# A change to a kernel

A Trainium2 kernel in raw Bass. Each change is traced through the code before it is run; then its result is given, and at the end why.

## The inputs

From the reference program:

~~~python
kernel_name = 'mk_flamingo_gated_d1_seqx_r4_21e41c'
~~~

The reference program's inputs, by name, type and shape:

~~~text
x: float32 [8, 256, 512]
ctx_2048: float32 [8, 256, 512]
g_xattn: float32 [1]
g_ffn: float32 [1]
L0_ffn_norm_w: float32 [512]
L0_ffn_gate_w: float32 [16, 512]
L0_ffn_gate_b: float32 [16]
L0_ffn_w1: float32 [16, 1024, 512]
L0_ffn_b1: float32 [16, 1024]
L0_ffn_w2: float32 [16, 512, 512]
L0_ffn_b2: float32 [16, 512]
~~~

## The kernel

This version passes the check below. Parts that the changes do not touch are left out, as marked.

~~~python
from contextlib import ExitStack
import concourse.bass as bass
from concourse import mybir
ALU = mybir.AluOpType
ACT = mybir.ActivationFunctionType
AX = mybir.AxisListType
F32 = mybir.dt.float32
F32R = mybir.dt.float32r
I32 = mybir.dt.int32
U32 = mybir.dt.uint32
P = 128
TOPK = 4
LIMIT = 7.0
ALPHA = 1.702
EPS = 1e-5
DMA = 16
PIECE = 1024
def gated_attention_moe(nc, x, ctx_k, ctx_v, gates_in, norm_w, gate_wt, gate_b, w_cat, b_cat, out):
    T, H = x.shape
    B = ctx_v.shape[0]
    S = T // B
    E = gate_b.shape[0]
    I = H
    J = S // P
    KT = H // P
    WCOLS = w_cat.shape[2]
    W1COLS = KT * 2 * I
    NP1 = W1COLS // PIECE
    NPW = WCOLS // PIECE
    BPE = T // P
    CAP = E * BPE
    MAXB = T * TOPK // P + E
    MAXG = MAXB + 4
    PAIRS = J * TOPK
    t_rows = nc.dram_tensor("t_rows", [T + P, H], F32, kind="Internal").ap()
    list_rows = nc.dram_tensor("list_rows", [P * CAP, 2], F32, kind="Internal").ap()
    with ExitStack() as ctx:
        def sb(name, shape, dt=F32, stack=ctx):
            return stack.enter_context(nc.sbuf_tensor(name, shape, dt))
        def sem(name):
            return ctx.enter_context(nc.semaphore(name))
# ... lines 42 to 59 left out
        raw = sb("raw", [P, WCOLS])
        w_hi = [sb("w_hi_even", [P, WCOLS], F32R), None]
        w_lo = [sb("w_lo_even", [P, WCOLS], F32R), None]
        bias = sb("bias", [P, 2, 3 * H])
        a = ExitStack()
        x_sb = sb("x_sb", [P, 4, J, H], F32, a)
# ... lines 66 to 71 left out
        base = sb("base", [P, J, H], F32, a)
# ... lines 73 to 109 left out
        w_hi[1] = sb("w_hi_odd", [P, WCOLS], F32R)
        w_lo[1] = sb("w_lo_odd", [P, WCOLS], F32R)
# ... lines 112 to 117 left out
        xt_hi = sb("xt_hi", [P, KT, P], F32R)
        xt_lo = sb("xt_lo", [P, KT, P], F32R)
# ... lines 120 to 127 left out
        ht_hi = sb("ht_hi", [P, KT, P], F32R)
        ht_lo = sb("ht_lo", [P, KT, P], F32R)
        y_sb = sb("y_sb", [P, H])
        y_out = sb("y_out", [P, H])
        ps = [ctx.enter_context(nc.psum_tensor(f"bank{i}", [P, 512], F32)) for i in range(7)]
        ps_s, ps_o, ps_t, ps_r = ps[0:2], ps[2:4], ps[4:6], ps[6]
        ps_a, ps_b, ps_y = ps[0], ps[1], ps[6]
        ps_x_hi, ps_x_lo = ps[2][:].bitcast(F32R), ps[3][:].bitcast(F32R)
        ps_h_hi, ps_h_lo = ps[4][:].bitcast(F32R), ps[5][:].bitcast(F32R)
# ... lines 137 to 147 left out
        x_in, k_in, v_in = sem("x_in"), sem("k_in"), sem("v_in")
# ... lines 149 to 164 left out
        pool_gate = sem("pool_gate")
        raw_in = [sem(f"raw_in{k}") for k in range(NPW)]
        bias_in = sem("bias_in")
        hi1_ready, hi2_ready = sem("hi1_ready"), sem("hi2_ready")
        lo1_ready, lo2_ready = sem("lo1_ready"), sem("lo2_ready")
        gathered = sem("gathered")
        xs_hi_ready, xs_lo_ready = sem("xs_hi_ready"), sem("xs_lo_ready")
        xt_mm, xt_hi_ready, xt_lo_ready = sem("xt_mm"), sem("xt_hi_ready"), sem("xt_lo_ready")
        a_mm, b_mm, a_read, b_read = sem("a_mm"), sem("b_mm"), sem("a_read"), sem("b_read")
        m_ready, sg_ready, hid_ready = sem("m_ready"), sem("sg_ready"), sem("hid_ready")
        hid_hi_ready, hid_lo_ready = sem("hid_hi_ready"), sem("hid_lo_ready")
        ht_mm, ht_hi_ready, ht_lo_ready = sem("ht_mm"), sem("ht_hi_ready"), sem("ht_lo_ready")
        y_mm, y_ready, yo_ready = sem("y_mm"), sem("y_ready"), sem("yo_ready")
        add_args, added = sem("add_args"), sem("added")
        x_v = x.rearrange("(b j p) h -> b p j h", j=J, p=P)
# ... lines 180 to 182 left out
        t_v = t_rows[0:T, :].rearrange("(b j p) h -> b p j h", j=J, p=P)
        def wait_past(eng, s, value):
            if not isinstance(value, int) or value > 0:
                eng.wait_ge(s, value)
        def at(view, b):
            return view[bass.ds(b, 1)].squeeze(0) if not isinstance(b, int) else view[b]
        def over_experts(eng, block, own=None):
            def inner(e, parity, start, end):
                with eng.If(start < end):
                    with eng.Fori(start, end) as before:
                        block(e, parity, before + 1, before, False)
            def expert(e, parity):
                before = eng.value_load(last_block[0:1, bass.ds(e - 1, 1)], min_val=0, max_val=MAXB)
                end = eng.value_load(last_block[0:1, bass.ds(e, 1)], min_val=0, max_val=MAXB)
                block(e, parity, before + 1, before, True)
                inner(e, parity, before + 1, end)
            end = eng.value_load(last_block[0:1, 0:1], min_val=0, max_val=MAXB)
            block(0, 0, 0, None, True)
            inner(0, 0, 0, end)
            with eng.Fori(1, E - 1, 2) as e:
                expert(e, 1)
# ... lines 204 to 208 left out
        def _(sp):
            for dst, src in ((gate_in_sb[:], gates_in.partition_broadcast(P)),
# ... lines 211 to 213 left out
                sp.dma_start(dst, src).then_inc(const_in, DMA)
            def load_raw(e, pieces):
                for k in pieces:
                    c = slice(k * PIECE, (k + 1) * PIECE)
                    sp.dma_start(raw[:, c], w_cat[bass.ds(e, 1), :, c].squeeze(0)).then_inc(raw_in[k], DMA)
            def load_bias(e, parity):
                sp.dma_start(bias[:, parity, :], b_cat[bass.ds(e, 1), :].squeeze(0).partition_broadcast(P)
                             ).then_inc(bias_in, DMA)
            def stage_a(b):
                if isinstance(b, int) and b == 0:
                    sp.dma_start(x_sb[:, 0], at(x_v, 0)).then_inc(x_in, DMA)
                    sp.dma_start(k_sb[:], at(k_v, 0)).then_inc(k_in, DMA)
                    sp.dma_start(v_sb[:], at(v_v, 0)).then_inc(v_in, DMA)
                    sp.wait_ge(x_in, DMA)
                    sp.dma_start(x_sb[:, 1], at(x_v, 1)).then_inc(x_in, DMA)
                    sp.wait_ge(pads_ready, 1)
                    sp.dma_start(list_rows.rearrange("(p c) w -> p c w", p=P), pads[:]).then_inc(pads_out, DMA)
                    sp.wait_ge(dve_const, 1)
# ... lines 232 to 234 left out
                    load_raw(0, range(NPW))
            def loads(b, x_too=True):
                if x_too:
                    sp.wait_ge(x_in, DMA * (b + 2))
                    sp.dma_start(x_sb[:, bass.ds((b + 2) % 4, 1)].squeeze(1), at(x_v, b + 2)).then_inc(x_in, DMA)
                sp.wait_ge(s_mm[KT - 1], b + 1)
                sp.dma_start(k_sb[:], at(k_v, b + 1)).then_inc(k_in, DMA)
                sp.wait_ge(o_mm[J - 1], b + 1)
                sp.dma_start(v_sb[:], at(v_v, b + 1)).then_inc(v_in, DMA)
            def stores(b):
                sp.wait_ge(base_ready, b + 1)
                sp.dma_start(at(out_v, b), base[:]).then_inc(base_out, DMA)
                sp.wait_ge(t_ready, b + 1)
                sp.dma_start(at(t_v, b), t_sb[:]).then_inc(t_out, DMA)
            stage_a(0)
            loads(0)
            with sp.Fori(0, B - 3) as b:
                stores(b)
                loads(b + 1)
            stores(B - 3)
            loads(B - 2, x_too=False)
            stores(B - 2)
            stores(B - 1)
            sp.wait_ge(list_out, DMA * PAIRS * B)
            sp.dma_start(lists[:, 0:CAP, :], list_rows.rearrange("(p c) w -> p c w", p=P)).then_inc(list_in, DMA)
            sp.wait_ge(table_ready, 1)
            load_bias(1, 1)
            sp.wait_ge(hi1_ready, 1)
            sp.wait_ge(lo1_ready, 1)
            load_raw(1, range(NP1))
            sp.wait_ge(hi2_ready, 1)
            sp.wait_ge(lo2_ready, 1)
            load_raw(1, range(NP1, NPW))
            def expert_loads(e, parity, last_prev):
                sp.wait_ge(y_ready, last_prev + 2)
                load_bias(e + 1, 1 - parity)
            def raw_loads(e):
                sp.wait_ge(hi1_ready, e + 2)
                sp.wait_ge(lo1_ready, e + 2)
                load_raw(e + 2, range(NP1))
                sp.wait_ge(hi2_ready, e + 2)
                sp.wait_ge(lo2_ready, e + 2)
                load_raw(e + 2, range(NP1, NPW))
            raw_loads(0)
            with sp.Fori(1, E - 3, 2) as e:
                for k, parity in ((0, 1), (1, 0)):
# ... lines 281 to 290 left out
        def _(pool):
# ... lines 292 to 321 left out
            def gather(g):
                if isinstance(g, int) and g == 0:
                    c = column(0)
                else:
                    c = column(g)
                    wait_past(pool, gathered, DMA * g)
                    pool.sem_inc(pool_gate, 1)
                pool.tensor_copy(gather_idx[:], lists[:, bass.ds(c, 1), 0]).then_inc(pool_own, 1)
                if not (isinstance(g, int) and g == 0):
                    wait_past(pool, xs_hi_ready, g)
                    wait_past(pool, xs_lo_ready, g)
                pool.wait_ge(pool_own, g + 1)
                pool.sem_inc(pool_gate, 1)
                pool.indirect_dma_start(
                    out=xg[:], out_offset=None, in_=t_rows,
                    in_offset=bass.IndirectOffsetOnAxis(ap=gather_idx[:], axis=0)).then_inc(gathered, DMA)
            def add_rows(g):
# ... lines 339 to 341 left out
                pool.tensor_copy(add_idx[:], lists[:, bass.ds(c, 1), 0])
                pool.tensor_copy(add_gate[:], lists[:, bass.ds(c, 1), 1]).then_inc(add_args, 1)
                pool.wait_ge(add_args, g + 1)
                pool.wait_ge(yo_ready, g + 2)
                pool.sem_inc(pool_gate, 1)
                pool.indirect_dma_start(
                    out=out, out_offset=bass.IndirectOffsetOnAxis(ap=add_idx[:], axis=0),
                    in_=y_out[:], in_offset=None, compute_op=ALU.add).then_inc(added, DMA)
            pool.tensor_copy(add_idx[:], pad_i[:]).then_inc(spare_ready, 1)
            pool.wait_ge(spare_ready, 1)
            pool.indirect_dma_start(
                out=out, out_offset=bass.IndirectOffsetOnAxis(ap=add_idx[:], axis=0),
                in_=zeros[:], in_offset=None, compute_op=ALU.add).then_inc(added, DMA)
            gather(0)
            gather(1)
            def block(e, parity, g, before, first):
                gather(g + 2)
                if before is not None:
                    add_rows(before)
            last = over_experts(pool, block)
            add_rows(last)
            pool.wait_ge(added, DMA * (last + 2))
            pool.wait_ge(gathered, DMA * (last + 3))
        @block_.scalar
        def _(act):
            act.wait_ge(const_in, 4 * DMA)
            act.activation(tanh_g[:], gate_in_sb[:], ACT.Tanh).then_inc(tanh_ready, 1)
            act.wait_ge(ident_ready, 1)
            act.activation(ident_r[:], ident[:], ACT.Copy).then_inc(ident_r_ready, 1)
            def roots(r):
                act.wait_ge(radicand_ready, r + 1)
                act.activation(root[:], radicand[:], ACT.Sqrt).then_inc(root_ready, 1)
            def sigmoids(b, ns):
                for n in ns:
                    act.wait_ge(s_mm[n], b + 1)
                    if n == 0:
                        wait_past(act, o_mm[J - 1], b)
                    act.activation(score[:, n, :], ps_s[n % 2][:], ACT.Sigmoid, scale=float(S) ** -0.5
                                   ).then_inc(s_sig[n], 1)
            def turned_out(b):
                act.wait_ge(tt_mm, b + 1)
                wait_past(act, logit_mm, b)
                for j in range(J):
                    ins = act.activation(t_t[:, j].rearrange("p k t -> p (k t)"), ps_t[j][:], ACT.Copy)
                ins.then_inc(tt_ready, 1)
            def gate_sigmoid(b):
                act.wait_ge(diff_ready, b + 1)
                act.activation(sig[:], diff[:], ACT.Sigmoid).then_inc(sig_ready, 1)
            roots(0)
            roots(1)
            sigmoids(0, range(KT))
            def round_(b):
                sigmoids(b, range(0, 2))
                roots(b + 1)
                sigmoids(b, range(2, KT))
                turned_out(b - 1)
                gate_sigmoid(b - 1)
            round_(1)
            with act.Fori(2, B) as b:
                round_(b)
            roots(B + 1)
            turned_out(B - 1)
            gate_sigmoid(B - 1)
            def split_hi(e, parity, k):
                c = slice(k * PIECE, (k + 1) * PIECE)
                act.wait_ge(raw_in[k], DMA * (e + 1))
                ins = act.activation(w_hi[parity][:, c], raw[:, c], ACT.Copy)
                if k == NP1 - 1:
                    ins.then_inc(hi1_ready, 1)
                if k == NPW - 1:
                    ins.then_inc(hi2_ready, 1)
            for k in range(NPW):
                split_hi(0, 0, k)
            act.wait_ge(table_ready, 1)
            def rows_hi(g):
                act.wait_ge(gathered, DMA * (g + 1))
                wait_past(act, xt_mm, g)
                act.activation(xs_hi[:], xg[:], ACT.Copy).then_inc(xs_hi_ready, 1)
            def rows_turned(g):
                act.wait_ge(xt_mm, g + 1)
                wait_past(act, b_mm, g)
                act.activation(xt_hi[:].rearrange("p k t -> p (k t)"), ps_x_hi, ACT.Copy).then_inc(xt_hi_ready, 1)
            act.sem_inc(ht_hi_ready, 1)
            act.sem_inc(yo_ready, 1)
            rows_hi(0)
            rows_turned(0)
            def hidden_turned(g):
                act.wait_ge(ht_mm, g + 1)
                act.activation(ht_hi[:].rearrange("p k t -> p (k t)"), ps_h_hi, ACT.Copy).then_inc(ht_hi_ready, 1)
            def scale_rows(g):
                act.wait_ge(y_ready, g + 2)
                act.wait_ge(add_args, g + 1)
                act.wait_ge(added, DMA * (g + 1))
                act.activation(y_out[:], y_sb[:], ACT.Copy, scale=add_gate[:, 0:1]).then_inc(yo_ready, 1)
            def block(e, parity, g, before, first):
                nxt = first and not (isinstance(e, int) and e == E - 1)
                rows_hi(g + 1)
                if nxt:
                    if before is not None:
                        act.wait_ge(b_mm, before + 1)
                    split_hi(e + 1, 1 - parity, 0)
                if before is not None:
                    hidden_turned(before)
                act.wait_ge(m_ready, g + 1)
                act.activation(up_s[:], up_m[:], ACT.Sigmoid, scale=ALPHA).then_inc(sg_ready, 1)
                if nxt:
                    for k in range(1, 3):
                        split_hi(e + 1, 1 - parity, k)
                rows_turned(g + 1)
                if nxt:
                    split_hi(e + 1, 1 - parity, 3)
                act.wait_ge(hid_ready, g + 1)
                act.activation(hid_hi[:], hid[:], ACT.Copy).then_inc(hid_hi_ready, 1)
                if before is not None:
                    scale_rows(before)
                if nxt:
                    if before is not None:
                        act.wait_ge(y_mm, before + 1)
                    for k in range(NP1, NPW):
                        split_hi(e + 1, 1 - parity, k)
            last = over_experts(act, block)
            hidden_turned(last)
            scale_rows(last)
        @block_.vector
        def _(dve):
            class Own:
                def __init__(self):
                    self.base, self.k = 0, 0
                def next_round(self, base):
                    self.base, self.k = base, 0
            own = Own()
            def link(ins, gate=False):
                own.k += 1
                ins.then_inc(vec, 1)
                dve.wait_ge(vec, own.base + own.k)
                if gate:
                    dve.sem_inc(dve_gate, 1)
# ... lines 479 to 501 left out
            def q_stats(b):
                dve.wait_ge(x_in, DMA * (b + 1))
                norm_stats(0, lambda j: x_of(b, j))
            def radicands():
                dve.tensor_scalar(radicand[:, 0, :], mv[:, 0, :, 1], EPS, None, ALU.add)
                link(dve.tensor_scalar(radicand[:, 1, :], mv[:, 1, :, 1], EPS, None, ALU.add))
                dve.scalar_tensor_tensor(out=radicand[:, 2, :], in0=radicand[:, 1, :], scalar=EPS,
                                         in1=mv[:, 1, :, 1], op0=ALU.mult, op1=ALU.add).then_inc(radicand_ready, 1)
            def inverses(r):
                dve.wait_ge(root_ready, r + 1)
                link(dve.reciprocal(inverse[:], root[:]))
                link(dve.tensor_tensor(rrms[:], inverse[:, 2, :], root[:, 1, :], ALU.mult))
            def q_rows(b):
                wait_past(dve, s_mm[KT - 1], b)
                for j in range(J):
                    ins = dve.tensor_scalar(q[:, j, :], x_of(b, j), mv[:, 0, j, 0:1], inverse[:, 0, j:j + 1],
                                            ALU.subtract, ALU.mult)
                ins.then_inc(q_ready, 1)
            def attended(b):
                for j in range(J):
                    dve.wait_ge(o_mm[j], b + 1)
                    ins = dve.scalar_tensor_tensor(out=x1[:, j, :], in0=ps_o[j][:], scalar=tanh_g[:, 0:1],
                                                   in1=x_of(b, j), op0=ALU.mult, op1=ALU.add)
                link(ins)
                dve.sem_inc(x1_ready, 1)
                norm_stats(1, lambda j: x1[:, j, :])
            def token_rows(b):
                for j in range(J):
                    ins = dve.tensor_scalar(z[:, j, :], x1[:, j, :], mv[:, 1, j, 0:1], inverse[:, 1, j:j + 1],
                                            ALU.subtract, ALU.mult)
                link(ins)
                wait_past(dve, t_out, DMA * b)
                wait_past(dve, tt_mm, b)
                for j in range(J):
                    ins = dve.scalar_tensor_tensor(out=t_sb[:, j, :], in0=z[:, j, :], scalar=rrms[:, j:j + 1],
                                                   in1=norm_w_bc[:], op0=ALU.mult, op1=ALU.mult)
                ins.then_inc(t_ready, 1)
                wait_past(dve, base_out, DMA * b)
                for j in range(J):
                    ins = dve.scalar_tensor_tensor(out=base[:, j, :], in0=z[:, j, :], scalar=tanh_g[:, 1:2],
                                                   in1=x1[:, j, :], op0=ALU.mult, op1=ALU.add)
                ins.then_inc(base_ready, 1)
# ... lines 544 to 592 left out
                        link(ins)
                ins.then_inc(carry_ready, 1)
            dve.wait_ge(tanh_ready, 1)
            link(dve.memset(mv[:], 1.0))
            dve.sem_inc(carry_ready, 1)
            for b in range(2):
                q_stats(b)
                radicands()
                inverses(b)
                q_rows(b)
            attended(0)
            q_stats(2)
            radicands()
            inverses(2)
            token_rows(0)
            q_rows(2)
            choose(0)
            start = own.base + own.k
            def round_(b, ahead):
                attended(b - 1)
                if ahead:
                    q_stats(b + 1)
                radicands()
                enter(b - 2)
                inverses(b + 1)
                token_rows(b - 1)
                if ahead:
                    q_rows(b + 1)
                choose(b - 1)
            links = 28
            round_(2, True)
            with dve.Fori(3, B - 1) as b:
                own.next_round(dve.snap(b * links + (start - 2 * links)))
                round_(b, True)
                assert own.k == links, own.k
            own.next_round(start + (B - 3) * links)
            round_(B - 1, False)
            round_(B, False)
            enter(B - 1)
            dve.wait_ge(count_mm, 1)
            link(dve.tensor_scalar(n_f[:], ps_r[:, 0:E], float(P - 1), None, ALU.add))
# ... lines 634 to 644 left out
            link(dve.tensor_reduce(col_g[:], passed[:, :, 0:E - 1], AX.X, ALU.add))
            link(dve.tensor_tensor(col_g[:], col_g[:], iota_g[:], ALU.add))
            dve.tensor_copy(block_col[:], col_g[:]).then_inc(table_ready, 1)
            def split_lo(e, parity, k):
                c = slice(k * PIECE, (k + 1) * PIECE)
                dve.wait_ge(raw_in[k], DMA * (e + 1))
                dve.wait_ge((hi1_ready, hi2_ready)[k >= NP1], e + 1)
                ins = dve.tensor_tensor(w_lo[parity][:, c], raw[:, c], w_hi[parity][:, c].bitcast(F32), ALU.subtract)
                if k == NP1 - 1:
                    ins.then_inc(lo1_ready, 1)
                if k == NPW - 1:
                    ins.then_inc(lo2_ready, 1)
            for k in range(NPW):
                split_lo(0, 0, k)
            dve.wait_ge(table_ready, 1)
            start_b = own.base + own.k
            links_b = 3
            def rows_lo(g):
                dve.wait_ge(xs_hi_ready, g + 1)
                dve.tensor_tensor(xs_lo[:], xg[:], xs_hi[:].bitcast(F32), ALU.subtract).then_inc(xs_lo_ready, 1)
            def rows_turned(g):
                dve.wait_ge(xt_mm, g + 1)
                wait_past(dve, b_mm, g)
                dve.tensor_copy(xt_lo[:].rearrange("p k t -> p (k t)"), ps_x_lo).then_inc(xt_lo_ready, 1)
            dve.sem_inc(ht_lo_ready, 1)
            dve.sem_inc(y_ready, 1)
            rows_lo(0)
            rows_turned(0)
            def hidden_turned(g):
                dve.wait_ge(ht_mm, g + 1)
                dve.tensor_copy(ht_lo[:].rearrange("p k t -> p (k t)"), ps_h_lo).then_inc(ht_lo_ready, 1)
            def out_rows(g, parity):
                dve.wait_ge(y_mm, g + 1)
                dve.wait_ge(yo_ready, g + 1)
                dve.tensor_tensor(y_sb[:], ps_y[:], bias[:, parity, 2 * I:], ALU.add).then_inc(y_ready, 1)
            def block(e, parity, g, before, first):
                nxt = first and not (isinstance(e, int) and e == E - 1)
                own.next_round(start_b if before is None else dve.snap(g * links_b + start_b))
                if first:
                    dve.wait_ge(bias_in, DMA * (e + 1))
                rows_lo(g + 1)
                dve.wait_ge(a_mm, g + 1)
                link(dve.tensor_tensor(up_a[:], ps_a[:], bias[:, parity, 0:I], ALU.add))
                dve.tensor_scalar(up_m[:], up_a[:], LIMIT, None, ALU.min).then_inc(m_ready, 1)
                if before is not None:
                    hidden_turned(before)
                if nxt:
                    split_lo(e + 1, 1 - parity, 0)
                dve.wait_ge(b_mm, g + 1)
                link(dve.tensor_tensor(up_b[:], ps_b[:], bias[:, parity, I:2 * I], ALU.add))
                link(dve.tensor_scalar(up_b[:], up_b[:], LIMIT, -LIMIT, ALU.min, ALU.max))
                dve.scalar_tensor_tensor(out=up_u[:], in0=up_b[:], scalar=1.0, in1=up_m[:],
                                         op0=ALU.add, op1=ALU.mult).then_inc(b_read, 1)
                rows_turned(g + 1)
                if nxt:
                    split_lo(e + 1, 1 - parity, 1)
                dve.wait_ge(sg_ready, g + 1)
                dve.wait_ge(b_read, g + 1)
                dve.tensor_tensor(hid[:], up_u[:], up_s[:], ALU.mult).then_inc(hid_ready, 1)
                if before is not None:
                    out_rows(before, 1 - parity if first else parity)
                dve.wait_ge(hid_hi_ready, g + 1)
                dve.tensor_tensor(hid_lo[:], hid[:], hid_hi[:].bitcast(F32), ALU.subtract).then_inc(hid_lo_ready, 1)
                if nxt:
                    for k in range(2, NPW):
                        split_lo(e + 1, 1 - parity, k)
            last = over_experts(dve, block)
            hidden_turned(last)
            out_rows(last, (E - 1) % 2)
        @block_.tensor
        def _(pe):
# ... lines 716 to 719 left out
            pe.wait_ge(pool_const, 3)
            def scores(b, ns):
                for n in ns:
                    if n == 0:
                        pe.wait_ge(q_ready, b + 1)
                        pe.wait_ge(k_in, DMA * (b + 1))
                    wait_past(pe, s_sig[(n + 2) % KT], b + 1 if n >= 2 else b)
                    for j in range(J):
                        ins = pe.matmul(ps_s[n % 2][:], q[:, j, n * P:(n + 1) * P], k_sb[:, j, :],
                                        start=j == 0, stop=j == J - 1)
                    ins.then_inc(s_mm[n], 1)
            def attend(b, j):
                if j == 0:
                    pe.wait_ge(v_in, DMA * (b + 1))
                    wait_past(pe, x1_ready, b)
                for n in range(KT):
                    pe.wait_ge(s_sig[n], b + 1)
                    ins = pe.matmul(ps_o[j][:], v_sb[:, n, j * P:(j + 1) * P], score[:, n, :],
                                    start=n == 0, stop=n == KT - 1)
                ins.then_inc(o_mm[j], 1)
# ... lines 740 to 764 left out
            scores(0, range(KT))
            attend(0, 0)
            attend(0, 1)
            def round_(b, with_ranks=True):
                scores(b, range(0, 2))
                if with_ranks:
                    ranks(b - 2)
                scores(b, range(2, 4))
                turn_t(b - 1)
                attend(b, 0)
                if with_ranks:
                    pe.wait_ge(entry_ready, b - 1)
                router(b - 1)
                attend(b, 1)
            round_(1, False)
            with pe.Fori(2, B) as b:
                round_(b)
# ... lines 782 to 787 left out
            pe.wait_ge(carry_ready, B + 1)
            pe.matmul(ps_r[:, 0:E], ones[:], carry[:], start=True, stop=True).then_inc(count_mm, 1)
            pe.wait_ge(table_ready, 1)
            def turn(dst_hi, dst_lo, src_hi, src_lo):
                for dst, src in ((dst_hi, src_hi), (dst_lo, src_lo)):
                    for k in range(KT):
                        c = slice(k * P, (k + 1) * P)
                        ins = pe.transpose(dst[:, c], src[:, c], ident_r[:])
                return ins
            def turn_rows(g):
                pe.wait_ge(xs_hi_ready, g + 1)
                pe.wait_ge(xs_lo_ready, g + 1)
                wait_past(pe, xt_hi_ready, g)
                wait_past(pe, xt_lo_ready, g)
                turn(ps_x_hi, ps_x_lo, xs_hi, xs_lo).then_inc(xt_mm, 1)
            def turn_hidden(g):
                pe.wait_ge(hid_hi_ready, g + 1)
                pe.wait_ge(hid_lo_ready, g + 1)
                pe.wait_ge(ht_hi_ready, g + 1)
                pe.wait_ge(ht_lo_ready, g + 1)
                turn(ps_h_hi, ps_h_lo, hid_hi, hid_lo).then_inc(ht_mm, 1)
            def product(dst, hi, lo, wh, wl, col, step):
                n = 0
                for k in range(KT):
                    c = slice(col + k * step, col + k * step + 512)
                    for lhs, rhs in ((hi, wh), (hi, wl), (lo, wh)):
                        ins = pe.matmul(dst[:], lhs[:, k, :], rhs[:, c], start=n == 0, stop=n == 3 * KT - 1)
                        n += 1
                return ins
            def down(g, parity):
                pe.wait_ge(ht_hi_ready, g + 2)
                pe.wait_ge(ht_lo_ready, g + 2)
                pe.wait_ge(y_ready, g + 1)
                product(ps_y, ht_hi, ht_lo, w_hi[parity], w_lo[parity], W1COLS, H).then_inc(y_mm, 1)
            turn_rows(0)
            def block(e, parity, g, before, first):
                if first:
                    pe.wait_ge(hi1_ready, e + 1)
                    pe.wait_ge(lo1_ready, e + 1)
                pe.wait_ge(xt_hi_ready, g + 1)
                pe.wait_ge(xt_lo_ready, g + 1)
                wait_past(pe, m_ready, g)
                product(ps_a, xt_hi, xt_lo, w_hi[parity], w_lo[parity], 0, 2 * I).then_inc(a_mm, 1)
                if before is not None:
                    turn_hidden(before)
                wait_past(pe, b_read, g)
                product(ps_b, xt_hi, xt_lo, w_hi[parity], w_lo[parity], I, 2 * I).then_inc(b_mm, 1)
                turn_rows(g + 1)
                if before is not None:
                    down(before, 1 - parity if first else parity)
                if first:
                    pe.wait_ge(hi2_ready, e + 1)
                    pe.wait_ge(lo2_ready, e + 1)
            last = over_experts(pe, block)
            turn_hidden(last)
            down(last, (E - 1) % 2)
def kernel(**inputs):
# ... lines 845 to 852 left out
    B, S, H = x.shape
    E, I2, _ = w1.shape
# ... lines 855 to 870 left out
    args = [nc.dram_tensor(k, v.shape, mybir.dt.from_np(v.dtype), kind="ExternalInput").ap()
            for k, v in arrays.items()]
    out = nc.dram_tensor("out_rows", [B * S + 128, H], F32, kind="ExternalOutput").ap()
# ... lines 874 to 877 left out
~~~

## The check

Each version is built for the chip and then run in the instruction-level simulator with its race detector on. The run must end, and the outputs must be finite and agree with the reference within bounds. A version can fail by a data race, a semaphore race, a deadlock, NaN or inf, wrong values, a read of memory that it has not written, or a refusal by the build. The simulator fills memory that was never written with NaN and refuses most reads of bytes that still belong to an earlier tile.

## Change 1, to the kernel above

~~~diff
--- before.py
+++ after.py
@@ -27,6 +27,7 @@
     W1COLS = KT * 2 * I
     NP1 = W1COLS // PIECE
     NPW = WCOLS // PIECE
+    HALF = NPW // 2
     BPE = T // P
     CAP = E * BPE
     MAXB = T * TOPK // P + E
@@ -165,15 +166,14 @@
         pool_gate = sem("pool_gate")
         raw_in = [sem(f"raw_in{k}") for k in range(NPW)]
         bias_in = sem("bias_in")
-        hi1_ready, hi2_ready = sem("hi1_ready"), sem("hi2_ready")
-        lo1_ready, lo2_ready = sem("lo1_ready"), sem("lo2_ready")
+        hi_ready, lo_ready = sem("hi_ready"), sem("lo_ready")
         gathered = sem("gathered")
         xs_hi_ready, xs_lo_ready = sem("xs_hi_ready"), sem("xs_lo_ready")
-        xt_mm, xt_hi_ready, xt_lo_ready = sem("xt_mm"), sem("xt_hi_ready"), sem("xt_lo_ready")
+        xt_mm, xt_ready = sem("xt_mm"), sem("xt_ready")
         a_mm, b_mm, a_read, b_read = sem("a_mm"), sem("b_mm"), sem("a_read"), sem("b_read")
         m_ready, sg_ready, hid_ready = sem("m_ready"), sem("sg_ready"), sem("hid_ready")
         hid_hi_ready, hid_lo_ready = sem("hid_hi_ready"), sem("hid_lo_ready")
-        ht_mm, ht_hi_ready, ht_lo_ready = sem("ht_mm"), sem("ht_hi_ready"), sem("ht_lo_ready")
+        ht_mm, ht_ready = sem("ht_mm"), sem("ht_ready")
         y_mm, y_ready, yo_ready = sem("y_mm"), sem("y_ready"), sem("yo_ready")
         add_args, added = sem("add_args"), sem("added")
         x_v = x.rearrange("(b j p) h -> b p j h", j=J, p=P)
@@ -186,18 +186,27 @@
                 eng.wait_ge(s, value)
         def at(view, b):
             return view[bass.ds(b, 1)].squeeze(0) if not isinstance(b, int) else view[b]
-        def over_experts(eng, block, own=None):
+        def over_experts(eng, block, alone=None):
             def inner(e, parity, start, end):
+                if alone is None:
+                    with eng.If(start < end):
+                        with eng.Fori(start, end) as before:
+                            block(e, parity, before + 1, before, 2)
+                    return
                 with eng.If(start < end):
-                    with eng.Fori(start, end) as before:
-                        block(e, parity, before + 1, before, False)
+                    block(e, parity, start + 1, start, 1)
+                    with eng.If(start + 1 < end):
+                        with eng.Fori(start + 1, end) as before:
+                            block(e, parity, before + 1, before, 2)
+                with eng.If(end <= start):
+                    alone(e, parity)
             def expert(e, parity):
                 before = eng.value_load(last_block[0:1, bass.ds(e - 1, 1)], min_val=0, max_val=MAXB)
                 end = eng.value_load(last_block[0:1, bass.ds(e, 1)], min_val=0, max_val=MAXB)
-                block(e, parity, before + 1, before, True)
+                block(e, parity, before + 1, before, 0)
                 inner(e, parity, before + 1, end)
             end = eng.value_load(last_block[0:1, 0:1], min_val=0, max_val=MAXB)
-            block(0, 0, 0, None, True)
+            block(0, 0, 0, None, 0)
             inner(0, 0, 0, end)
             with eng.Fori(1, E - 1, 2) as e:
                 expert(e, 1)
@@ -224,8 +233,9 @@
                     sp.dma_start(x_sb[:, 0], at(x_v, 0)).then_inc(x_in, DMA)
                     sp.dma_start(k_sb[:], at(k_v, 0)).then_inc(k_in, DMA)
                     sp.dma_start(v_sb[:], at(v_v, 0)).then_inc(v_in, DMA)
-                    sp.wait_ge(x_in, DMA)
-                    sp.dma_start(x_sb[:, 1], at(x_v, 1)).then_inc(x_in, DMA)
+                    for i in (1, 2):
+                        sp.wait_ge(x_in, DMA * i)
+                        sp.dma_start(x_sb[:, i], at(x_v, i)).then_inc(x_in, DMA)
                     sp.wait_ge(pads_ready, 1)
                     sp.dma_start(list_rows.rearrange("(p c) w -> p c w", p=P), pads[:]).then_inc(pads_out, DMA)
                     sp.wait_ge(dve_const, 1)
@@ -235,8 +245,8 @@
                     load_raw(0, range(NPW))
             def loads(b, x_too=True):
                 if x_too:
-                    sp.wait_ge(x_in, DMA * (b + 2))
-                    sp.dma_start(x_sb[:, bass.ds((b + 2) % 4, 1)].squeeze(1), at(x_v, b + 2)).then_inc(x_in, DMA)
+                    sp.wait_ge(x_in, DMA * (b + 3))
+                    sp.dma_start(x_sb[:, bass.ds((b + 3) % 4, 1)].squeeze(1), at(x_v, b + 3)).then_inc(x_in, DMA)
                 sp.wait_ge(s_mm[KT - 1], b + 1)
                 sp.dma_start(k_sb[:], at(k_v, b + 1)).then_inc(k_in, DMA)
                 sp.wait_ge(o_mm[J - 1], b + 1)
@@ -248,33 +258,31 @@
                 sp.dma_start(at(t_v, b), t_sb[:]).then_inc(t_out, DMA)
             stage_a(0)
             loads(0)
-            with sp.Fori(0, B - 3) as b:
+            with sp.Fori(0, B - 4) as b:
                 stores(b)
                 loads(b + 1)
-            stores(B - 3)
-            loads(B - 2, x_too=False)
+            for b in range(B - 4, B - 2):
+                stores(b)
+                loads(b + 1, x_too=False)
             stores(B - 2)
             stores(B - 1)
             sp.wait_ge(list_out, DMA * PAIRS * B)
             sp.dma_start(lists[:, 0:CAP, :], list_rows.rearrange("(p c) w -> p c w", p=P)).then_inc(list_in, DMA)
             sp.wait_ge(table_ready, 1)
             load_bias(1, 1)
-            sp.wait_ge(hi1_ready, 1)
-            sp.wait_ge(lo1_ready, 1)
-            load_raw(1, range(NP1))
-            sp.wait_ge(hi2_ready, 1)
-            sp.wait_ge(lo2_ready, 1)
-            load_raw(1, range(NP1, NPW))
+            sp.wait_ge(gathered, 2 * DMA)
+            for k in range(NPW):
+                sp.wait_ge(hi_ready, k + 1)
+                sp.wait_ge(lo_ready, k + 1)
+                load_raw(1, [k])
             def expert_loads(e, parity, last_prev):
                 sp.wait_ge(y_ready, last_prev + 2)
                 load_bias(e + 1, 1 - parity)
             def raw_loads(e):
-                sp.wait_ge(hi1_ready, e + 2)
-                sp.wait_ge(lo1_ready, e + 2)
-                load_raw(e + 2, range(NP1))
-                sp.wait_ge(hi2_ready, e + 2)
-                sp.wait_ge(lo2_ready, e + 2)
-                load_raw(e + 2, range(NP1, NPW))
+                for k in range(NPW):
+                    sp.wait_ge(hi_ready, NPW * (e + 1) + k + 1)
+                    sp.wait_ge(lo_ready, NPW * (e + 1) + k + 1)
+                    load_raw(e + 2, [k])
             raw_loads(0)
             with sp.Fori(1, E - 3, 2) as e:
                 for k, parity in ((0, 1), (1, 0)):
@@ -354,7 +362,7 @@
                 in_=zeros[:], in_offset=None, compute_op=ALU.add).then_inc(added, DMA)
             gather(0)
             gather(1)
-            def block(e, parity, g, before, first):
+            def block(e, parity, g, before, nth):
                 gather(g + 2)
                 if before is not None:
                     add_rows(before)
@@ -368,6 +376,10 @@
             act.activation(tanh_g[:], gate_in_sb[:], ACT.Tanh).then_inc(tanh_ready, 1)
             act.wait_ge(ident_ready, 1)
             act.activation(ident_r[:], ident[:], ACT.Copy).then_inc(ident_r_ready, 1)
+            def split_hi(e, parity, k):
+                c = slice(k * PIECE, (k + 1) * PIECE)
+                act.wait_ge(raw_in[k], DMA * (e + 1))
+                act.activation(w_hi[parity][:, c], raw[:, c], ACT.Copy).then_inc(hi_ready, 1)
             def roots(r):
                 act.wait_ge(radicand_ready, r + 1)
                 act.activation(root[:], radicand[:], ACT.Sqrt).then_inc(root_ready, 1)
@@ -390,28 +402,22 @@
             roots(0)
             roots(1)
             sigmoids(0, range(KT))
-            def round_(b):
+            for k in range(NPW):
+                split_hi(0, 0, k)
+            def round_(b, before=True):
                 sigmoids(b, range(0, 2))
                 roots(b + 1)
                 sigmoids(b, range(2, KT))
+                if before:
+                    gate_sigmoid(b - 2)
                 turned_out(b - 1)
-                gate_sigmoid(b - 1)
-            round_(1)
+            round_(1, False)
             with act.Fori(2, B) as b:
                 round_(b)
             roots(B + 1)
+            gate_sigmoid(B - 2)
             turned_out(B - 1)
             gate_sigmoid(B - 1)
-            def split_hi(e, parity, k):
-                c = slice(k * PIECE, (k + 1) * PIECE)
-                act.wait_ge(raw_in[k], DMA * (e + 1))
-                ins = act.activation(w_hi[parity][:, c], raw[:, c], ACT.Copy)
-                if k == NP1 - 1:
-                    ins.then_inc(hi1_ready, 1)
-                if k == NPW - 1:
-                    ins.then_inc(hi2_ready, 1)
-            for k in range(NPW):
-                split_hi(0, 0, k)
             act.wait_ge(table_ready, 1)
             def rows_hi(g):
                 act.wait_ge(gathered, DMA * (g + 1))
@@ -420,46 +426,47 @@
             def rows_turned(g):
                 act.wait_ge(xt_mm, g + 1)
                 wait_past(act, b_mm, g)
-                act.activation(xt_hi[:].rearrange("p k t -> p (k t)"), ps_x_hi, ACT.Copy).then_inc(xt_hi_ready, 1)
-            act.sem_inc(ht_hi_ready, 1)
+                act.activation(xt_hi[:].rearrange("p k t -> p (k t)"), ps_x_hi, ACT.Copy)
+                act.activation(xt_lo[:].rearrange("p k t -> p (k t)"), ps_x_lo, ACT.Copy).then_inc(xt_ready, 1)
+            act.sem_inc(ht_ready, 1)
             act.sem_inc(yo_ready, 1)
             rows_hi(0)
             rows_turned(0)
             def hidden_turned(g):
                 act.wait_ge(ht_mm, g + 1)
-                act.activation(ht_hi[:].rearrange("p k t -> p (k t)"), ps_h_hi, ACT.Copy).then_inc(ht_hi_ready, 1)
+                act.activation(ht_hi[:].rearrange("p k t -> p (k t)"), ps_h_hi, ACT.Copy)
+                act.activation(ht_lo[:].rearrange("p k t -> p (k t)"), ps_h_lo, ACT.Copy).then_inc(ht_ready, 1)
             def scale_rows(g):
                 act.wait_ge(y_ready, g + 2)
                 act.wait_ge(add_args, g + 1)
                 act.wait_ge(added, DMA * (g + 1))
                 act.activation(y_out[:], y_sb[:], ACT.Copy, scale=add_gate[:, 0:1]).then_inc(yo_ready, 1)
-            def block(e, parity, g, before, first):
-                nxt = first and not (isinstance(e, int) and e == E - 1)
+            def splits(e, pieces):
+                return [] if isinstance(e, int) and e == E - 1 else pieces
+            def block(e, parity, g, before, nth):
+                share = splits(e, (range(0, HALF), range(HALF, NPW), [])[nth])
                 rows_hi(g + 1)
-                if nxt:
-                    if before is not None:
+                for k in share[0:1]:
+                    if nth == 0 and before is not None:
                         act.wait_ge(b_mm, before + 1)
-                    split_hi(e + 1, 1 - parity, 0)
+                    split_hi(e + 1, 1 - parity, k)
                 if before is not None:
                     hidden_turned(before)
                 act.wait_ge(m_ready, g + 1)
                 act.activation(up_s[:], up_m[:], ACT.Sigmoid, scale=ALPHA).then_inc(sg_ready, 1)
-                if nxt:
-                    for k in range(1, 3):
-                        split_hi(e + 1, 1 - parity, k)
+                for k in share[1:2]:
+                    split_hi(e + 1, 1 - parity, k)
                 rows_turned(g + 1)
-                if nxt:
-                    split_hi(e + 1, 1 - parity, 3)
                 act.wait_ge(hid_ready, g + 1)
                 act.activation(hid_hi[:], hid[:], ACT.Copy).then_inc(hid_hi_ready, 1)
+                for k in share[2:]:
+                    split_hi(e + 1, 1 - parity, k)
                 if before is not None:
                     scale_rows(before)
-                if nxt:
-                    if before is not None:
-                        act.wait_ge(y_mm, before + 1)
-                    for k in range(NP1, NPW):
-                        split_hi(e + 1, 1 - parity, k)
-            last = over_experts(act, block)
+            def alone(e, parity):
+                for k in splits(e, range(HALF, NPW)):
+                    split_hi(e + 1, 1 - parity, k)
+            last = over_experts(act, block, alone)
             hidden_turned(last)
             scale_rows(last)
         @block_.vector
@@ -593,6 +600,11 @@
                         link(ins)
                 ins.then_inc(carry_ready, 1)
             dve.wait_ge(tanh_ready, 1)
+            def split_lo(e, parity, k):
+                c = slice(k * PIECE, (k + 1) * PIECE)
+                dve.wait_ge(hi_ready, NPW * e + k + 1)
+                dve.tensor_tensor(w_lo[parity][:, c], raw[:, c], w_hi[parity][:, c].bitcast(F32), ALU.subtract
+                                  ).then_inc(lo_ready, 1)
             link(dve.memset(mv[:], 1.0))
             dve.sem_inc(carry_ready, 1)
             for b in range(2):
@@ -600,34 +612,35 @@
                 radicands()
                 inverses(b)
                 q_rows(b)
-            attended(0)
             q_stats(2)
-            radicands()
-            inverses(2)
-            token_rows(0)
-            q_rows(2)
-            choose(0)
-            start = own.base + own.k
-            def round_(b, ahead):
+            def round_(b, q_row, q_stat, chosen_before=True):
                 attended(b - 1)
-                if ahead:
-                    q_stats(b + 1)
                 radicands()
-                enter(b - 2)
+                if chosen_before:
+                    choose(b - 2)
                 inverses(b + 1)
                 token_rows(b - 1)
-                if ahead:
+                if q_row:
                     q_rows(b + 1)
-                choose(b - 1)
+                if chosen_before:
+                    enter(b - 2)
+                if q_stat:
+                    q_stats(b + 2)
+            round_(1, True, True, chosen_before=False)
+            for k in range(NPW):
+                split_lo(0, 0, k)
+            start = own.base + own.k
             links = 28
-            round_(2, True)
-            with dve.Fori(3, B - 1) as b:
+            round_(2, True, True)
+            with dve.Fori(3, B - 2) as b:
                 own.next_round(dve.snap(b * links + (start - 2 * links)))
-                round_(b, True)
+                round_(b, True, True)
                 assert own.k == links, own.k
-            own.next_round(start + (B - 3) * links)
-            round_(B - 1, False)
-            round_(B, False)
+            own.next_round(start + (B - 4) * links)
+            round_(B - 2, True, False)
+            round_(B - 1, False, False)
+            round_(B, False, False)
+            choose(B - 1)
             enter(B - 1)
             dve.wait_ge(count_mm, 1)
             link(dve.tensor_scalar(n_f[:], ps_r[:, 0:E], float(P - 1), None, ALU.add))
@@ -645,71 +658,51 @@
             link(dve.tensor_reduce(col_g[:], passed[:, :, 0:E - 1], AX.X, ALU.add))
             link(dve.tensor_tensor(col_g[:], col_g[:], iota_g[:], ALU.add))
             dve.tensor_copy(block_col[:], col_g[:]).then_inc(table_ready, 1)
-            def split_lo(e, parity, k):
-                c = slice(k * PIECE, (k + 1) * PIECE)
-                dve.wait_ge(raw_in[k], DMA * (e + 1))
-                dve.wait_ge((hi1_ready, hi2_ready)[k >= NP1], e + 1)
-                ins = dve.tensor_tensor(w_lo[parity][:, c], raw[:, c], w_hi[parity][:, c].bitcast(F32), ALU.subtract)
-                if k == NP1 - 1:
-                    ins.then_inc(lo1_ready, 1)
-                if k == NPW - 1:
-                    ins.then_inc(lo2_ready, 1)
-            for k in range(NPW):
-                split_lo(0, 0, k)
             dve.wait_ge(table_ready, 1)
             start_b = own.base + own.k
             links_b = 3
             def rows_lo(g):
                 dve.wait_ge(xs_hi_ready, g + 1)
                 dve.tensor_tensor(xs_lo[:], xg[:], xs_hi[:].bitcast(F32), ALU.subtract).then_inc(xs_lo_ready, 1)
-            def rows_turned(g):
-                dve.wait_ge(xt_mm, g + 1)
-                wait_past(dve, b_mm, g)
-                dve.tensor_copy(xt_lo[:].rearrange("p k t -> p (k t)"), ps_x_lo).then_inc(xt_lo_ready, 1)
-            dve.sem_inc(ht_lo_ready, 1)
             dve.sem_inc(y_ready, 1)
             rows_lo(0)
-            rows_turned(0)
-            def hidden_turned(g):
-                dve.wait_ge(ht_mm, g + 1)
-                dve.tensor_copy(ht_lo[:].rearrange("p k t -> p (k t)"), ps_h_lo).then_inc(ht_lo_ready, 1)
             def out_rows(g, parity):
                 dve.wait_ge(y_mm, g + 1)
                 dve.wait_ge(yo_ready, g + 1)
                 dve.tensor_tensor(y_sb[:], ps_y[:], bias[:, parity, 2 * I:], ALU.add).then_inc(y_ready, 1)
-            def block(e, parity, g, before, first):
-                nxt = first and not (isinstance(e, int) and e == E - 1)
+            def splits(e, pieces):
+                return [] if isinstance(e, int) and e == E - 1 else pieces
+            def block(e, parity, g, before, nth):
+                share = splits(e, (range(0, HALF), range(HALF, NPW), [])[nth])
                 own.next_round(start_b if before is None else dve.snap(g * links_b + start_b))
-                if first:
+                if nth == 0:
                     dve.wait_ge(bias_in, DMA * (e + 1))
                 rows_lo(g + 1)
+                for k in share[0:1]:
+                    split_lo(e + 1, 1 - parity, k)
                 dve.wait_ge(a_mm, g + 1)
                 link(dve.tensor_tensor(up_a[:], ps_a[:], bias[:, parity, 0:I], ALU.add))
                 dve.tensor_scalar(up_m[:], up_a[:], LIMIT, None, ALU.min).then_inc(m_ready, 1)
-                if before is not None:
-                    hidden_turned(before)
-                if nxt:
-                    split_lo(e + 1, 1 - parity, 0)
+                for k in share[1:2]:
+                    split_lo(e + 1, 1 - parity, k)
                 dve.wait_ge(b_mm, g + 1)
                 link(dve.tensor_tensor(up_b[:], ps_b[:], bias[:, parity, I:2 * I], ALU.add))
                 link(dve.tensor_scalar(up_b[:], up_b[:], LIMIT, -LIMIT, ALU.min, ALU.max))
                 dve.scalar_tensor_tensor(out=up_u[:], in0=up_b[:], scalar=1.0, in1=up_m[:],
                                          op0=ALU.add, op1=ALU.mult).then_inc(b_read, 1)
-                rows_turned(g + 1)
-                if nxt:
-                    split_lo(e + 1, 1 - parity, 1)
                 dve.wait_ge(sg_ready, g + 1)
                 dve.wait_ge(b_read, g + 1)
                 dve.tensor_tensor(hid[:], up_u[:], up_s[:], ALU.mult).then_inc(hid_ready, 1)
                 if before is not None:
-                    out_rows(before, 1 - parity if first else parity)
+                    out_rows(before, 1 - parity if nth == 0 else parity)
                 dve.wait_ge(hid_hi_ready, g + 1)
                 dve.tensor_tensor(hid_lo[:], hid[:], hid_hi[:].bitcast(F32), ALU.subtract).then_inc(hid_lo_ready, 1)
-                if nxt:
-                    for k in range(2, NPW):
-                        split_lo(e + 1, 1 - parity, k)
-            last = over_experts(dve, block)
-            hidden_turned(last)
+                for k in share[2:]:
+                    split_lo(e + 1, 1 - parity, k)
+            def alone(e, parity):
+                for k in splits(e, range(HALF, NPW)):
+                    split_lo(e + 1, 1 - parity, k)
+            last = over_experts(dve, block, alone)
             out_rows(last, (E - 1) % 2)
         @block_.tensor
         def _(pe):
@@ -765,17 +758,16 @@
             scores(0, range(KT))
             attend(0, 0)
             attend(0, 1)
-            def round_(b, with_ranks=True):
-                scores(b, range(0, 2))
-                if with_ranks:
+            def round_(b, before=True):
+                scores(b, range(KT))
+                if before:
                     ranks(b - 2)
-                scores(b, range(2, 4))
+                attend(b, 0)
                 turn_t(b - 1)
-                attend(b, 0)
-                if with_ranks:
+                attend(b, 1)
+                if before:
                     pe.wait_ge(entry_ready, b - 1)
                 router(b - 1)
-                attend(b, 1)
             round_(1, False)
             with pe.Fori(2, B) as b:
                 round_(b)
@@ -797,14 +789,12 @@
             def turn_rows(g):
                 pe.wait_ge(xs_hi_ready, g + 1)
                 pe.wait_ge(xs_lo_ready, g + 1)
-                wait_past(pe, xt_hi_ready, g)
-                wait_past(pe, xt_lo_ready, g)
+                wait_past(pe, xt_ready, g)
                 turn(ps_x_hi, ps_x_lo, xs_hi, xs_lo).then_inc(xt_mm, 1)
             def turn_hidden(g):
                 pe.wait_ge(hid_hi_ready, g + 1)
                 pe.wait_ge(hid_lo_ready, g + 1)
-                pe.wait_ge(ht_hi_ready, g + 1)
-                pe.wait_ge(ht_lo_ready, g + 1)
+                pe.wait_ge(ht_ready, g + 1)
                 turn(ps_h_hi, ps_h_lo, hid_hi, hid_lo).then_inc(ht_mm, 1)
             def product(dst, hi, lo, wh, wl, col, step):
                 n = 0
@@ -815,17 +805,15 @@
                         n += 1
                 return ins
             def down(g, parity):
-                pe.wait_ge(ht_hi_ready, g + 2)
-                pe.wait_ge(ht_lo_ready, g + 2)
+                pe.wait_ge(ht_ready, g + 2)
                 pe.wait_ge(y_ready, g + 1)
                 product(ps_y, ht_hi, ht_lo, w_hi[parity], w_lo[parity], W1COLS, H).then_inc(y_mm, 1)
             turn_rows(0)
-            def block(e, parity, g, before, first):
-                if first:
-                    pe.wait_ge(hi1_ready, e + 1)
-                    pe.wait_ge(lo1_ready, e + 1)
-                pe.wait_ge(xt_hi_ready, g + 1)
-                pe.wait_ge(xt_lo_ready, g + 1)
+            def block(e, parity, g, before, nth):
+                if nth == 0:
+                    pe.wait_ge(hi_ready, NPW * e + NP1)
+                    pe.wait_ge(lo_ready, NPW * e + NP1)
+                pe.wait_ge(xt_ready, g + 1)
                 wait_past(pe, m_ready, g)
                 product(ps_a, xt_hi, xt_lo, w_hi[parity], w_lo[parity], 0, 2 * I).then_inc(a_mm, 1)
                 if before is not None:
@@ -834,10 +822,10 @@
                 product(ps_b, xt_hi, xt_lo, w_hi[parity], w_lo[parity], I, 2 * I).then_inc(b_mm, 1)
                 turn_rows(g + 1)
                 if before is not None:
-                    down(before, 1 - parity if first else parity)
-                if first:
-                    pe.wait_ge(hi2_ready, e + 1)
-                    pe.wait_ge(lo2_ready, e + 1)
+                    down(before, 1 - parity if nth == 0 else parity)
+                if nth == 0:
+                    pe.wait_ge(hi_ready, NPW * (e + 1))
+                    pe.wait_ge(lo_ready, NPW * (e + 1))
             last = over_experts(pe, block)
             turn_hidden(last)
             down(last, (E - 1) % 2)
~~~

### Trace

1. The hunks in order.
 - Constants: `HALF`.
 - Semaphores: the `hi1/hi2/lo1/lo2` set becomes `hi_ready`, `lo_ready`. The `xt_*_ready` pair becomes `xt_ready`, the `ht_*_ready` pair `ht_ready`.
 - `over_experts`: flag `nth` in place of `first`, and an `alone` path.
 - SP: x is loaded three ahead into `x_sb`; `raw` is reloaded piece by piece, after a new wait on `gathered`.
 - Pool: a renamed parameter.
 - ACT: expert 0's `split_hi` moves into the attention phase; `gate_sigmoid` runs one round later; ACT also copies `ps_x_lo`, `ps_h_lo` into `xt_lo`, `ht_lo`; splits are shared between two blocks.
 - DVE: the round is reordered, `q_stats` two ahead, `choose` a round later, `split_lo` early, both turned copies removed.
 - PE: the round is reordered; waits use the new counts.

2. Sizes. `scores` used pieces 0..3 with banks 512 wide, so KT = 4 and H = I = 512. W1COLS = 4096 and NP1 = 4. `down` reads 4 more columns of 512, so WCOLS = 6144, NPW = 6, HALF = 3. `share[0:1]`, `[1:2]`, `[2:]` cover each half of three pieces once. No buffer is added.

3. x slots. Does the load of x(b+3) overwrite rows still in use? `stage_a` loads 0, 1, 2 and `loads(0)` loads 3: four slots. `loads(b + 1)` fills slot (b+4)%4, that of x(b), after `stores(b)` waited `base_ready` b+1. DVE raises that in `token_rows(b)`, after `attended(b)`, the last reader of x(b). The loop ends with `loads(B-4)`, giving x(B-1); the two trips after it bring k and v up to B-1. `q_stats(3)` at the end of round 1 needs 64 on `x_in`, which `loads(0)` supplies without DVE's later work.

4. DVE counts. Round b computes radicand r = b+1 from stats left by the previous round's `q_stats(b+1)`; `q_rows(b+1)` reads `mv[:, 0]` before `q_stats(b+2)` rewrites it. `radicands` now directly follows `norm_stats(1, ...)`; the opening loop already runs `radicands` directly after `norm_stats(0, ...)`, so the same function served that neighbour. Each round still has the same functions, hence 28 links. Round 3 starts at start + 28. The loop runs b = 3..B-3, so with round 2 that is B-4 rounds, matching `start + (B - 4) * links`. `choose` covers 0..B-2 in rounds 2..B, then B-1; `enter` likewise.

5. Does the delayed choose close a cycle? In round b DVE raises `radicand_ready` before `choose(b-2)`. ACT does scores 0 and 1, `roots(b+1)`, scores 2 and 3, `gate_sigmoid(b-2)`, `turned_out(b-1)`. PE scores need q(b), made in DVE round b-1. Logits b-2 come from PE round b-1. So even if `choose` waits for the sigmoid itself, ACT can reach it. `q_rows(b+1)` needs only `scores(b)`, which PE issues before `ranks(b-2)`. `turn_t(b-1)` needs `token_rows(b-1)`, which precedes `enter`. `router(b-1)` is last and waits `entry_ready` b-1. No cycle in the printed lines; the bodies of `choose`, `enter`, `ranks`, `turn_t` are partly left out.

6. Gate counts on ACT: rounds 2..B-1 do 0..B-3, then B-2 and B-1. Every index once.

7. Expert 0's splits. `w_hi_even`, `w_lo_even`, `raw` are allocated outside stack `a`, so early writes hit no attention buffer. ACT waits `raw_in[k]` 16; DVE waits `hi_ready` k+1, which follows it, so the dropped DVE wait is covered. ACT splits before `roots(2)`, while DVE round 1 waits for `root_ready` 3; the splits need only the SP load, and later DVE splits need only ACT.

8. Reload of `raw`. Piece k of expert 1 waits for both counters to reach k+1, that is, both readers of that piece. Middle case e = 3: expert 5 piece 2 waits 6*4+3 = 27, which is exactly expert 4 piece 2. Counters rise in piece order since 0..2 precede 3..5 on either path. `gathered` 32 needs `gather(1)`, which waits `xs_hi_ready` and `xs_lo_ready` 1; ACT and DVE raise these before their first block. No hang there.

9. Overwrites of weights. In expert e's first block, g, pieces 0..2 of the other parity follow `act.wait_ge(b_mm, before + 1)`, the last reader of W1 columns. Piece 3 is also W1. Pieces 4 and 5 are W2, and the old `y_mm` wait is gone. Is `down(before)` over? `scale_rows(before)` in the first block waits `y_ready` before+2, raised by `out_rows` after `y_mm` before+1. The second block and `alone` both come after it. For e = 0 nobody has read odd weights yet. DVE's `w_lo` is ordered through `hi_ready` for pieces 0..2 and by its own `y_mm` wait for the rest.

10. The turned copies on ACT. The first of each pair has no increment; the second's increment stands for both, since the Trainium skill's TensorE page calls the ACT queue strict FIFO. The VectorE page's warning concerns data dependent instructions on one engine; here the two copies use disjoint banks (2, 3 or 4, 5) and buffers. First use of `xt_lo` by ACT, over attention memory, follows `table_ready`, the last attention result of DVE.

11. Waits that left DVE. `xs_lo` overwrite: DVE waits `xs_hi_ready` g+1, issued after ACT waited `xt_mm` g. `hid_lo` overwrite: DVE waits `hid_hi_ready` g+1, and ACT had waited `ht_mm` g before writing it. `ht_lo`: `turn_hidden(g)` is issued on PE behind `down(g-1)`, and matmuls complete in program order. PE refills banks 2, 3 only with `xt_ready` g and banks 4, 5 with `ht_ready` g+1; the initial `act.sem_inc(ht_ready, 1)` keeps that offset.

12. Progress of a first block, g = 5, before = 4. ACT: rows 6, piece 0, hidden 4, sigmoid, piece 1, rows turned 6, `hid_hi`, piece 2, scale 4. DVE: `xs_lo` 6, lo 0, `up_m`, lo 1, `up_b`, hid, out 4, `hid_lo`, lo 2. Each DVE lo waits for an ACT piece issued before ACT needs the next DVE result. The raw pieces for e+1 come from `raw_loads(e-1)`; it needs splits of expert e, all done in e-1. The SP lines joining bias and raw loads are left out in part. PE's end wait 6(e+1) concerns pieces finished in the previous expert. With one block, `alone` finishes 3..5.

13. `inner(0, 0, 0, end)` now calls `block(0, 0, 1, 0, 1)` with plain integers, so `dve.snap(g * links_b + start_b)` takes an integer. Whether the builder accepts this, and an empty `If` for expert E-1, is not settled by a printed line. The block still has 3 links, so the value 3 + start_b is right.

14. No fault follows from the printed lines. The riskiest access is the write of W2 pieces without `y_mm`, closed by `act.wait_ge(y_ready, g + 2)` in `scale_rows`. The residual risks are the integer `snap` and the partly hidden `choose`/`enter`. The forecast is a pass.

Verdict before the run: it passes the check (chance of passing: 77 in 100).

### Result

The version passed the check.

## Why change 1 passed

A near version deadlocked:

~~~text
DeadlockException: Deadlock detected!
simulate(): machine quiescent with 9 timeline(s) still parked — deadlock:
  Core 0: DVE waits for ACT, ACT waits for PE, PE waits for DVE.
  The program has branches, so an instruction said to be still to come may never run.
  Core 0: DVE is stuck at I-2052 (Reciprocal, kernel.py:515): root_ready (Sem118) is 3 and must be >= 4. ACT I-1332 (Activation, kernel.py:383) would add 1, but comes 5 instructions after I-1325, where ACT is stuck; 1 more instruction would add to it.
[cut]
~~~

From that version to this one (the hunks that bear on the fault; 4 others are left out):

~~~diff
--- before.py
+++ after.py
@@ -609,12 +613,5 @@
                 inverses(b)
                 q_rows(b)
-            attended(0)
-            radicands()
-            inverses(2)
-            token_rows(0)
             q_stats(2)
-            for k in range(NPW):
-                split_lo(0, 0, k)
-            start = own.base + own.k
             def round_(b, q_row, q_stat, chosen_before=True):
                 attended(b - 1)
@@ -630,4 +627,8 @@
                 if q_stat:
                     q_stats(b + 2)
+            round_(1, True, True, chosen_before=False)
+            for k in range(NPW):
+                split_lo(0, 0, k)
+            start = own.base + own.k
             links = 28
             round_(2, True, True)
@@ -664,4 +665,5 @@
                 dve.wait_ge(xs_hi_ready, g + 1)
                 dve.tensor_tensor(xs_lo[:], xg[:], xs_hi[:].bitcast(F32), ALU.subtract).then_inc(xs_lo_ready, 1)
+            dve.sem_inc(y_ready, 1)
             rows_lo(0)
             def out_rows(g, parity):
~~~

The easiest place to break the kernel is the start-up of the DVE rounds. PE's `scores(b)` waits `q_ready` b+1. ACT's `roots(b + 1)` stands after `sigmoids(b, range(0, 2))`, so root b+1 needs those scores. DVE round b waits for that root in `inverses(b + 1)` before `q_rows(b + 1)`, so q(b) must come from round b-1. For q(2) that is `round_(1, True, True, chosen_before=False)`. `q_stats(2)` runs ahead of it, so root 2 covers x(2).

The near version spelled round 1 out as `attended(0)`, `radicands()`, `inverses(2)`, `token_rows(0)`, then `q_stats(2)`, with no `q_rows(2)`. Only two increments of `q_ready` existed, while `scores(2)` needs 3. DVE in round 2 stopped at the Reciprocal of `inverses(3)`: "root_ready (Sem118) is 3 and must be >= 4". ACT was stuck ahead of `roots(3)`, likely in `sigmoids(2, range(0, 2))`, and PE likely at `q_ready` 3. The message gives the cycle DVE, ACT, PE but does not name `q_ready`. The deciding rule comes from the code: every engine meets its waits in program order.

The near version also lacked `dve.sem_inc(y_ready, 1)`. `down(0)` waits `y_ready` 1, and `out_rows(0)`, which would raise it, waits for `down(0)`. That would be a later hang (not run alone).

On a chip. No chip run of this version is shown, and a pass in the simulator leaves that open.

The trace in hindsight. Step 5 decided it: "PE scores need q(b), made in DVE round b-1" is the dependency that the near version broke. Steps 3 and 4 supply the x load, the statistics and the counts for it. The trace did not single out q(2), and its last step ranked the W2 overwrite as riskiest; that is closed by `act.wait_ge(y_ready, g + 2)` in `scale_rows`, as step 9 says.



Step 5 leaned on the partly hidden `choose`, `enter`, `ranks` and `turn_t`, and step 12 on left-out SP lines. The result settles for the checker the two doubts of step 13, the integer `snap` and the empty `If`, and the ordering of the hidden bodies.

To carry over. When a software-pipelined round is shifted or its prologue rewritten, list for the first steady round each value it consumes and name the prologue call that produces it, with its semaphore count. Check seed increments such as `y_ready` in the same way.
